# A change to a kernel

A Trainium2 kernel in raw Bass. Each change is traced through the code before it is run; then its result is given, and at the end why.

## The kernel

This version passes the check below. Parts that the changes do not touch are left out, as marked.

~~~python
import itertools
from contextlib import ExitStack
import concourse.bass as bass
from concourse import mybir
F32 = mybir.dt.float32
F32R = mybir.dt.float32r
BF16 = mybir.dt.bfloat16
I32 = mybir.dt.int32
ALU = mybir.AluOpType
ACT = mybir.ActivationFunctionType
AX = mybir.AxisListType
P = 128
class Ring:
    def __init__(self, banks, ready, emptied):
        self.banks, self.ready, self.emptied = banks, ready, emptied
        self.order, self.engine, self.nth, self.index = [], [], [], {}
        self.claimed = 0
    def add(self, name, engine):
        self.index[name] = len(self.order)
        self.nth.append(self.engine.count(engine) + 1)
        self.order.append(name)
        self.engine.append(engine)
    def bank(self, name):
        return self.banks[self.index[name] % len(self.banks)]
    def made(self, name):
        return self.ready, self.index[name] + 1
    def freed(self, name):
        k = self.index[name]
        return self.emptied[self.engine[k]], self.nth[k]
    def tenant(self, name):
        k = self.index[name]
        assert k == self.claimed, (name, self.order[self.claimed])
        self.claimed += 1
        return self.order[k - len(self.banks)] if k >= len(self.banks) else None
def spread(ap, axis, count):
    shape = list(ap.shape)
    return ap.unsqueeze(axis).broadcast_to(shape[:axis] + [count] + shape[axis:])
def decoder_layer(nc, x, ctx_in, Wh, bh, Wq, bq, Wk, bk, Wv, bv, beta, ln_w, ln_b, Wo, bo,
                  XWq, XWk, XWv, XWo, Xbo, gate_w, sh_gate, sh_up, sh_down, rt_gate, rt_up, rt_down,
                  r_scratch, routed, out):
    B, S, D = x.shape
    DE = ctx_in.shape[2]
    INNER = XWq.shape[1]
    DH = 64
    XH = INNER // DH
    AH = 16
    E, _, I = rt_gate.shape
    GB = 4
    NG = B // GB
    NC = 4
    NK = INNER // P
    EPS = 1e-5
    KVW = D + AH
    TOKENS = B * S
    ROW = 2 * D + 1
    REGION = TOKENS + P
    ROUND1 = (TOKENS - GB * S) // P - (E - 1)
    ROUND2 = TOKENS // P - ROUND1 + E - 1
    TILES = ROUND1 + ROUND2
    RING = 15
    assert S == P and D == P and NG == 8 and XH == 16 and NK == 8 and I == 2 * P
    ctx = ExitStack()
    with ctx:
        def sb(name, shape, dt=F32):
            return ctx.enter_context(nc.sbuf_tensor(name, shape, dt))
        def sem(name):
            return ctx.enter_context(nc.semaphore(name))
# ... lines 68 to 110 left out
        V = sb("V", [P, 2, INNER])
# ... lines 112 to 121 left out
        before = sb("before", [P, P], BF16)
# ... lines 123 to 147 left out
        upto = sb("upto", [1, E, E])
        tile_no = sb("tile_no", [1, ROUND1, E])
        tile_off = sb("tile_off", [1, ROUND1])
        cnt = sb("cnt", [1, E])
        over = sb("over", [1, E, TOKENS // P])
# ... lines 153 to 157 left out
        stride = sb("stride", [1, E])
        passed = sb("passed", [1, ROUND1, E])
        skipped = sb("skipped", [1, ROUND1, E])
        t_expert = sb("t_expert", [1, ROUND1])
        t_row = sb("t_row", [1, ROUND1])
        row_tab = sb("row_tab", [1, 2, ROUND1], I32)
        gu_tab = sb("gu_tab", [1, 2, ROUND1], I32)
        dn_tab = sb("dn_tab", [1, 2, ROUND1], I32)
        ends = list(itertools.accumulate([2 * GB * D, GB * (3 * D + AH), GB * D, GB * D, GB * D], initial=0))
        xin, hkv, attn, hw, hb = [s1_work[:, a:b] for a, b in zip(ends, ends[1:])]
# ... lines 168 to 177 left out
        rt_dn = kT[:].rearrange("p a k n -> p (a k n)")[:, 0:E * I // P * D]
        rec = prob[:].rearrange("p a n -> p (a n)")[:, 0:RING * ROW].rearrange("p (a b) -> p a b", a=RING)
        recT = oT[:, 0, 0:2 * P].rearrange("p (a b) -> p a b", a=2)
        tanh4 = oT[:, 0, 2 * P:2 * P + 3 * I].rearrange("p (a b) -> p a b", a=3)
        act4 = V[:, 0, 0:3 * I].rearrange("p (a b) -> p a b", a=3)
        w4 = [qT[:, 0].rearrange("p k n -> p (k n)")[:, 2 * I * r:2 * I * (r + 1)] for r in range(3)]
        yo = probT[:, 0, 0:RING * D].rearrange("p (a b) -> p a b", a=RING)
        EVEN = XH * S // ROW
        bank = [ctx.enter_context(nc.psum_tensor(f"bank{i}", [P, 512], F32)) for i in range(8)]
# ... lines 187 to 236 left out
        blank_in = sem("blank_rows_written")
        rec_in = [sem(f"tile_landed_{i}") for i in range(RING)]
        out_in = [sem(f"tile_written_{i}") for i in range(RING)]
        ft_ready = sem("tile_turned")
        ft_copied = sem("tile_turned_copied")
# ... lines 242 to 251 left out
        FIRST, LAST = -7, B
        S1_AT = [FIRST] + [GB * g - 6 for g in range(1, NG)]
        F_AT = [GB * g + GB for g in range(NG - 1)]
# ... lines 255 to 265 left out
        PE_F = {(1, 3): "turn h", (2, 0): "logits", (2, 2): "rank", (2, 1): "gate and up 0",
                (5, 0): "gate and up 1", (5, 1): "down"}
        ACT_F = {(1, 3): "copy h^T", (2, 0): "score", (2, 1): "tanh 0", (5, 0): "tanh 1"}
        DVE_F = {(1, 1): "normalise", (1, 3): "h^T low", (2, 0): "route", (2, 3): "rows", (2, 1): "activate 0",
                 (5, 0): "activate 1", (5, 1): "shared"}
        POOL_F = {(0, 3): "rstd", (2, 3): "record", (5, 2): "scatter 0", (5, 3): "scatter 1",
                  (6, 0): "scatter 2", (6, 1): "scatter 3"}
        L6 = F_AT[-1]
        LATE = {(L6, 3): ("normalise",), (L6 + 1, 0): ("turn h", "copy h^T", "h^T low"),
# ... lines 275 to 278 left out
        MOVED = {(NG - 2, step): beat for beat, steps_ in LATE.items() for step in steps_}
# ... lines 280 to 286 left out
        def steps_at(table_, starts, n, b):
            return [(g, step) for g, a in enumerate(starts) for (slot, beat), step in table_.items()
                    if MOVED.get((g, step), (a + slot, int(beat))) == (n, b)]
        PE_TAIL = {3: ["turn h"], 4: ["logits"], 5: ["gate and up 0"], 6: ["rank"], 7: ["gate and up 1"],
                   9: ["down"]}
        ACT_TAIL = {3: ["copy h^T"], 5: ["score", "tanh 0"], 7: ["tanh 1"]}
        DVE_TAIL = {2: ["normalise"], 3: ["h^T low"], 4: ["route"], 5: ["activate 0"], 6: ["rows"], 7: ["activate 1"],
                    9: ["shared"]}
        POOL_TAIL = {1: ["rstd"], 6: ["record"], 9: ["scatter 0"], 10: ["scatter 1"], 11: ["scatter 2"],
                     12: ["scatter 3"]}
        TABLE_STEPS = (7, 8, 10)
# ... lines 298 to 302 left out
        F_BANKS = {"turn h": [("h", "ffn")], "logits": [("l", "ffn")],
                   "gate and up 0": [("g0", "ffn"), ("u0", "ffn")], "rank": [("k", "ffn")],
                   "gate and up 1": [("g1", "ffn"), ("u1", "ffn")], "down": [("d", "ffn")]}
        EARLY_K = {(-5, 0): ((0, 0), (0, 1), (0, 2)), (-5, 1): ((0, 3), (1, 0)), (-5, 3): ((1, 1),),
                   (-4, 1): ((1, 2), (1, 3))}
        def qk_of(n, b):
            early = [("k", pair, i) for pair, i in EARLY_K.get((n, b), ())]
            part = "k" if n % 2 else "q"
            pair = (n + 3) // 2 if n % 2 else (n + 2) // 2
            return early + [(part, pair, b)] * ((2 if part == "k" else 0) <= pair < B // 2)
        def v_of(n, b):
            if (n, b) == (-4, 1):
                return [(0, 0), (0, 1)]
            return [(n + 1, b // 2)] * (b % 2 and 0 < n + 1 < B)
        def qk_engine(part, pair, i):
            return "act" if i % 2 or (part == "k" and pair < 2) else "dve"
        def live(m):
            return 0 <= m < B
# ... lines 321 to 351 left out
        def ffn_ring(g):
            return r2 if g == NG - 1 else r1
        CONSTS_FIRST = 3
        CONSTS_BIAS = CONSTS_FIRST + 3
        CONSTS_S1 = CONSTS_BIAS + D // AH
        CONSTS = CONSTS_S1 + 14
# ... lines 358 to 361 left out
        def load_one(engine, cell, top):
            return nc.values_load(cell, engines=[engine], min_val=0, max_val=top,
                                  skip_runtime_bounds_check_because="VectorE clamps the table on both sides")
        @block.sync
        def _(sp):
            def load_x(g):
                sp.dma_start(xin[:, g % 2], x[GB * g:GB * g + GB].rearrange("b s d -> s b d"))\
                    .then_inc(x_in[g % 2], 16)
            def load_ctx(g):
                sp.dma_start(ctx_nat[:], ctx_in[GB * g:GB * g + GB].rearrange("b s d -> s b d"))\
                    .then_inc(c_in, 16)
            bc = lambda v: v.partition_broadcast(P)
            load_x(0)
            sp.dma_start(rawkvh[:, 0:D], Wh).then_inc(w_in, 16)
            sp.dma_start(rawkvh[:, D:2 * D], Wk).then_inc(w_in, 16)
            sp.dma_start(rawkvh[:, 2 * D:], Wv).then_inc(w_in, 16)
            sp.dma_start(rawq1, Wq).then_inc(w_in, 16)
            sp.dma_start(bq_col[:], bq.rearrange("(p o) -> p o", o=1)).then_inc(bq_in, 16)
            load_ctx(0)
            sp.dma_start(rawk, XWk).then_inc(wx_in[0], 16)
            sp.dma_start(lnw_bc[:], bc(ln_w)).then_inc(wl_in, 16)
            sp.dma_start(lnb_bc[:], bc(ln_b)).then_inc(wl_in, 16)
            sp.dma_start(wo[:], Wo).then_inc(wo_in, 16)
            sp.dma_start(rawq, XWq).then_inc(wx_in[1], 16)
            sp.dma_start(bo_bc[:], bc(bo)).then_inc(wl_in, 16)
            sp.dma_start(xbo_bc[:], bc(Xbo)).then_inc(wl_in, 16)
            load_x(1)
            sp.dma_start(rawv, XWv).then_inc(wx_in[2], 16)
            sp.dma_start(xwo[:], XWo.rearrange("(j p) n -> p j n", p=P)).then_inc(xwo_in, 16)
            sp.dma_start(gate[:], gate_w).then_inc(wm_in, 16)
            sp.dma_start(rawgu[:, 0:I], sh_gate).then_inc(wm_in, 16)
            sp.dma_start(rawgu[:, I:], sh_up).then_inc(wm_in, 16)
            sp.dma_start(sh_dn[:], sh_down.rearrange("(k p) n -> p k n", p=P)).then_inc(wm_in, 16)
            sp.wait_ge(consts, CONSTS)
            for e in range(E + 1):
                sp.dma_start(routed[e * REGION:e * REGION + P, :], blank[:]).then_inc(blank_in, 16)
            for g in range(1, NG):
                sp.wait_ge(*r1.made((g - 1, 13)))
                load_ctx(g)
                if g + 1 < NG:
                    sp.wait_ge(x1_in, g)
                    load_x(g + 1)
            sp.wait_ge(*r1.made((NG - 1, 10)))
            sp.wait_ge(x1_in, NG)
            gu_v = rt_gu.rearrange("p (e c) -> p e c", e=E)
            sp.dma_start(gu_v[:, :, 0:I], rt_gate.rearrange("e h i -> h e i")).then_inc(wr_in, 16)
            sp.dma_start(gu_v[:, :, I:], rt_up.rearrange("e h i -> h e i")).then_inc(wr_in, 16)
            sp.wait_ge(s_ready, 4 * (B - 2))
            sp.dma_start(rt_dn.rearrange("p (k n) -> p k n", n=D),
                         rt_down.rearrange("e (k p) n -> p (e k) n", p=P)).then_inc(wr_in, 16)
            def load_tile(j):
                if j >= RING:
                    sp.wait_ge(out_in[j % RING], 16 * (j // RING))
                half, i = (0, j) if j < ROUND1 else (1, j - ROUND1)
                first_row = load_one(mybir.EngineType.SP, row_tab[0:1, half, i:i + 1], E * REGION)
                sp.dma_start(rec[:, j % RING, :], routed[bass.ds(first_row, P), :]).then_inc(rec_in[j % RING], 16)
            sp.wait_ge(*r1.made(("T", B - 2, NC - 1)))
            sp.wait_ge(table, TABLE_1)
            sp.wait_ge(blank_in, 16 * (E + 1))
            sp.wait_ge(routed_in[0], 16 * GB * (NG // 2))
            sp.wait_ge(routed_in[1], 16 * GB * (NG // 2 - 1))
            for j in range(ROUND1):
                if j == EVEN:
                    sp.wait_ge(*r1.made(("T", B - 1, NC - 1)))
                load_tile(j)
            sp.wait_ge(routed_in[1], 16 * GB * (NG // 2))
            sp.wait_ge(table, TABLE_2)
            for j in range(ROUND1, TILES):
                load_tile(j)
        @block.gpsimd
        def _(pool):
            def rstd_of(k, g):
                pool.wait_ge(stat_in[k], g + 1)
                nc.gpsimd.tensor_tensor(rstd[:, k], var_eps[:, k], neg_half[:], ALU.pow).then_inc(rstd_in[k], 1)
            def normalise(dst, src, k, c, g):
                pool.wait_ge(rstd_in[k], g + 1)
                nc.gpsimd.tensor_tensor(dst, src, spread(mv[:, k, :, 0], 2, D), ALU.subtract).then_inc(centred[c], 1)
                pool.wait_ge(centred[c], g)
                nc.gpsimd.tensor_tensor(dst, dst, spread(rstd[:, k], 2, D), ALU.mult).then_inc(normed[k], 1)
            def s1(g, step):
                if step == "rstd of x":
                    rstd_of(0, g)
                if step == "normalise x" and g > 0:
                    pool.wait_ge(*r1.made((g - 1, 12)))
                    normalise(xn[:], xin[:, g % 2], 0, 0, g)
                if step == "normalise x1" and g > 0:
                    normalise(x1n[:], x1[:], 2, 1, g)
                if step == "gate terms":
                    pool.wait_ge(*r1.freed((g, 4)))
                    nc.gpsimd.tensor_tensor(hw[:], hkv[:, :, 0:D], spread(lnw_bc[:], 1, GB), ALU.mult)
                    nc.gpsimd.tensor_tensor(hb[:], hkv[:, :, 0:D], spread(lnb_bc[:], 1, GB), ALU.mult)\
                        .then_inc(gate_in, 1)
                if step == "rstd of attention":
                    rstd_of(1, g)
                if step == "rstd of x1":
                    rstd_of(2, g)
                if step == "residual":
                    pool.wait_ge(x1_in, g + 1)
                    nc.gpsimd.tensor_tensor(x1b[:, g % 2], x1[:], spread(xbo_bc[:], 1, GB), ALU.add)\
                        .then_inc(x1b_in, 1)
            def ffn(g, step):
                if step == "rstd":
                    pool.wait_ge(x2_in, g + 1)
                    nc.gpsimd.tensor_tensor(rstd3[:], var3[:], neg_half[:], ALU.pow).then_inc(rstd3_in, 1)
                if step == "record":
                    if g >= 2:
                        pool.wait_ge(routed_in[g % 2], 16 * GB * (g // 2))
                    pool.wait_ge(score_in, g + 1)
                    nc.gpsimd.tensor_tensor(record[:, g % 2, :, 0:D], h3[:], spread(score[:, 1], 2, D), ALU.mult)\
                        .then_inc(rec_h, 1)
                    nc.gpsimd.iota(record[:, g % 2, :, 2 * D].bitcast(I32), [[S, GB]], base=GB * S * g,
                                   channel_multiplier=1).then_inc(rec_t, 1)
                if step.startswith("scatter"):
                    pool.wait_ge(rows_in, g + 1)
                    pool.wait_ge(rec_x, g + 1)
                    pool.wait_ge(rec_h, g + 1)
                    pool.wait_ge(rec_t, g + 1)
                    b = int(step[-1])
                    pool.indirect_dma_start(
                        routed, bass.IndirectOffsetOnAxis(ap=row_i[:, g % 2, b:b + 1], axis=0),
                        record[:, g % 2, b, :], None).then_inc(routed_in[g % 2], 16)
            def norm_probs(m, c):
                pool.wait_ge(rec_done, 2 * m + c // 2 + 1)
                cols = slice(c * NC * S, (c + 1) * NC * S)
                view = prob[:, m % 2, cols].rearrange("p (h k) -> p h k", k=S)
                nc.gpsimd.tensor_tensor(view, view, spread(rden[:, m % 2, c * NC:(c + 1) * NC], 2, S), ALU.mult)\
                    .then_inc(norm_done, 1)
            nc.gpsimd.memset(neg_half[:], -0.5).then_inc(consts, 1)
            nc.gpsimd.memset(ident[:], 0.0).then_inc(consts, 1)
            pool.wait_ge(consts, 2)
            nc.gpsimd.affine_select(out=ident[:], in_=ident[:], compare_op=ALU.not_equal, fill=1.0, base=0,
                                    pattern=[[-1, P]], channel_multiplier=1).then_inc(consts, 1)
            s1(0, "rstd of x")
            nc.gpsimd.memset(hkv[:, :, 3 * D:], 1.0).then_inc(consts, 1)
            nc.gpsimd.memset(head_mask[:], 0.0).then_inc(consts, 1)
            pool.wait_ge(wb_in, 16 * 4)
            nc.gpsimd.tensor_tensor(b_hkv[:, 0:D], b_hkv[:, 0:D], beta_bc[:], ALU.add).then_inc(consts, 1)
            hm = head_mask[:].rearrange("p (m h) -> p m h", h=AH)
            for d in range(D // AH):
                pool.wait_ge(consts, CONSTS_BIAS - 1 if d == 0 else CONSTS_BIAS + d)
                nc.gpsimd.affine_select(out=hm, in_=hm, compare_op=ALU.not_equal, fill=1.0, base=-AH * d,
                                        pattern=[[0, KVW // AH], [-1, AH]], channel_multiplier=1)\
                    .then_inc(consts, 1)
            pool.wait_ge(wl_in, 16 * 4)
            s1(0, "gate terms")
            nc.gpsimd.memset(before[:], 1.0).then_inc(consts, 1)
            pool.wait_ge(consts, CONSTS_S1 + 1)
            nc.gpsimd.affine_select(out=before[:], in_=before[:], compare_op=ALU.is_gt, fill=0.0, base=0,
                                    pattern=[[1, P]], channel_multiplier=-1).then_inc(consts, 1)
            nc.gpsimd.memset(ones16[:], 1.0).then_inc(consts, 1)
            ramp = dict(channel_multiplier=0, allow_small_or_imprecise_dtypes=True)
            nc.gpsimd.iota(expert_m[:], [[0, GB], [1, E]], base=-E, **ramp).then_inc(consts, 1)
            nc.gpsimd.iota(next_row[:], [[REGION, E]], base=P, **ramp).then_inc(consts, 1)
            nc.gpsimd.memset(blank[:, 0:2 * D], 0.0).then_inc(consts, 1)
            nc.gpsimd.iota(blank[:, 2 * D:].bitcast(I32), [[0, 1]], base=TOKENS, channel_multiplier=1)\
                .then_inc(consts, 1)
            s1(0, "rstd of attention")
            nc.gpsimd.iota(region[:], [[REGION, E]], base=P, **ramp).then_inc(consts, 1)
            nc.gpsimd.iota(steps[:], [[0, E], [P, TOKENS // P]], base=0, **ramp).then_inc(consts, 1)
            nc.gpsimd.iota(tile_no[:], [[1, ROUND1], [0, E]], base=0, **ramp).then_inc(consts, 1)
            nc.gpsimd.iota(tile_off[:], [[P, ROUND1]], base=0, **ramp).then_inc(consts, 1)
            nc.gpsimd.memset(taken[:], 0.0).then_inc(consts, 1)
            nc.gpsimd.memset(upto[:], 1.0).then_inc(consts, 1)
            pool.wait_ge(consts, CONSTS - 1)
            nc.gpsimd.affine_select(out=upto[:], in_=upto[:], compare_op=ALU.is_ge, fill=0.0, base=0,
                                    pattern=[[1, E], [-1, E]], channel_multiplier=0).then_inc(consts, 1)
            EARLY = ("rstd of x", "gate terms", "rstd of attention")
            for n in range(FIRST, B):
                for b in range(NC):
                    if b == 0 and live(n):
                        norm_probs(n, 2)
                        norm_probs(n, 3)
                    if b == 2 and live(n + 1):
                        norm_probs(n + 1, 0)
                        norm_probs(n + 1, 1)
                    for g, step in steps_at(POOL_S1, S1_AT, n, b):
                        if g > 0 or step not in EARLY:
                            s1(g, step)
                    for g, step in steps_at(POOL_F, F_AT, n, b):
                        ffn(g, step)
            def written(j):
                pool.wait_ge(out_in[j % RING], 16 * (j // RING + 1))
            def write_out(j):
                if 4 <= j <= ROUND1:
                    written(j - 4)
                if j == ROUND1:
                    for i in range(1, 4):
                        written(j - 4 + i)
                pool.wait_ge(y_done, j + 1)
                pool.indirect_dma_start(
                    out.rearrange("b s d -> (b s) d"),
                    bass.IndirectOffsetOnAxis(ap=rec[:, j % RING, 2 * D:].bitcast(I32), axis=0),
                    yo[:, j % RING, :], None, bounds_check=TOKENS - 1, oob_is_err=False)\
                    .then_inc(out_in[j % RING], 16)
            for j in range(TILES + 3):
                if 0 <= j - 3 < TILES:
                    write_out(j - 3)
                for step in POOL_TAIL.get(j, ()):
                    ffn(NG - 1, step)
            for j in range(TILES - RING, TILES):
                pool.wait_ge(out_in[j % RING], 16 * (j // RING + 1))
        @block.vector
        def _(dve):
            linked = [0]
            def link(ins):
                ins.then_inc(chain, 1)
                linked[0] += 1
                dve.wait_ge(chain, linked[0])
            def stats_of(k, src):
                for b in range(GB):
                    last = nc.vector.bn_stats(stats[:, k, b, :], src[:, b, :])
                link(last)
                for b in range(GB):
                    last = nc.vector.bn_aggr(mv[:, k, b, :], stats[:, k, b, :])
                link(last)
                nc.vector.tensor_scalar(var_eps[:, k], mv[:, k, :, 1], EPS, None, ALU.add).then_inc(stat_in[k], 1)
            def normalise_first(dst, src, k):
                dve.wait_ge(rstd_in[k], 1)
                for b in range(GB):
                    last = nc.vector.tensor_scalar(dst[:, b, :], src[:, b, :], mv[:, k, b, 0:1], rstd[:, k, b:b + 1],
                                                   ALU.subtract, ALU.mult)
                last.then_inc(normed[k], 1)
            def made(ring, name):
                dve.wait_ge(*ring.made(name))
                return ring.bank(name)
            def s1(g, step):
                if step == "stats of x":
                    dve.wait_ge(x_in[g % 2], 16 * (g // 2 + 1))
                    stats_of(0, xin[:, g % 2])
                    if g == 0:
                        dve.wait_ge(consts, CONSTS_FIRST)
                        normalise_first(xn, xin[:, 0], 0)
                        dve.wait_ge(w1_hi, 1)
                        nc.vector.tensor_tensor(wkvh_lo[:], rawkvh, wkvh_hi[:].bitcast(F32), ALU.subtract)
                        nc.vector.tensor_tensor(wq_lo[:], rawq1, wq_hi[:].bitcast(F32), ALU.subtract)\
                            .then_inc(w1_lo, 1)
                if step == "x^T low":
                    ps = made(r1, (g, 0))
                    dve.wait_ge(xT_hi, g + 1)
                    nc.vector.tensor_tensor(xnT_lo[:], ps[:], xnT_hi[:].bitcast(F32), ALU.subtract)\
                        .then_inc(r1.emptied["s1_dve"], 1)
                if step in ("first pair", "second pair"):
                    for u in ((1, 2) if step == "first pair" else (3, 4)):
                        ps = made(r1, (g, u))
                        if u == 1 and g > 0:
                            dve.wait_ge(gate_in, g)
                        nc.vector.tensor_tensor(hkv[:, u - 1, 0:3 * D], ps[:, 0:3 * D], b_hkv[:], ALU.add)\
                            .then_inc(r1.emptied["s1_dve"], 1)
                if step == "mask":
                    for u in (6, 7):
                        ps = made(r1, (g, u))
                        for j in range(2):
                            last = nc.vector.tensor_tensor(kvm[:, 2 * (u - 6) + j, :],
                                                           ps[:, j * KVW:(j + 1) * KVW], head_mask[:], ALU.mult)
                        last.then_inc(r1.emptied["s1_dve"], 1)
                if step == "attention":
                    for u in (8, 9):
                        ps = made(r1, (g, u))
                        v = ps[:, 0:2 * KVW].rearrange("p (b n) -> p b n", n=KVW)
# ... lines 621 to 672 left out
            def ffn(g, step):
                ring = ffn_ring(g)
                if step == "normalise":
                    dve.wait_ge(rstd3_in, g + 1)
                    for b in range(GB):
                        last = nc.vector.tensor_scalar(h3[:, b, :], x2[:, g % 2, b, :], mv3[:, g % 2, b, 0:1],
                                                       rstd3[:, b:b + 1], ALU.subtract, ALU.mult)
                    last.then_inc(h3_in, 1)
                if step == "h^T low":
                    ps = made(ring, (g, "h"))
                    dve.wait_ge(h3_hi, g + 1)
                    nc.vector.tensor_tensor(h3T_lo[:], ps[:], h3T_hi[:].bitcast(F32), ALU.subtract)\
                        .then_inc(ring.emptied["ffn"], 1)
                if step == "route":
                    ps = made(ring, (g, "l"))
                    lg = ps[:, 0:GB * E].rearrange("p (b e) -> p b e", e=E)
                    nc.vector.tensor_reduce(top[:], lg, AX.X, ALU.max).then_inc(top_in, 1)
                    dve.wait_ge(top_in, g + 1)
                    nc.vector.tensor_tensor(found[:], lg, spread(top[:], 2, E), ALU.is_equal)\
                        .then_inc(ring.emptied["ffn"], 1)
                    dve.wait_ge(*ring.freed((g, "l")))
                    link(nc.vector.tensor_tensor(found[:], found[:], expert_m[:], ALU.mult))
                    link(nc.vector.tensor_reduce(pick[:], found[:], AX.X, ALU.min))
                    nc.vector.tensor_tensor(onehot[:], expert_m[:], spread(pick[:], 2, E), ALU.is_equal)\
                        .then_inc(oh_in, 1)
                if step in ("activate 0", "activate 1"):
                    k = int(step[-1])
                    gps = ring.bank((g, f"g{k}"))
                    dve.wait_ge(tanh_in, 2 * g + k + 1)
                    nc.vector.scalar_tensor_tensor(out=act3[:, k, :], in0=act3[:, k, :], scalar=1.0, in1=gps[:],
                                                   op0=ALU.add, op1=ALU.mult).then_inc(ring.emptied["ffn"], 1)
                    ups = made(ring, (g, f"u{k}"))
                    dve.wait_ge(*ring.freed((g, f"g{k}")))
                    nc.vector.scalar_tensor_tensor(out=act3[:, k, :], in0=act3[:, k, :], scalar=0.5, in1=ups[:],
                                                   op0=ALU.mult, op1=ALU.mult).then_inc(ring.emptied["ffn"], 1)
                if step == "rows":
                    dve.wait_ge(score_t, g + 1)
                    nc.vector.tensor_scalar(score[:, 1, :], score[:, 0, :], 0.5, 0.5, ALU.mult, ALU.add)\
                        .then_inc(score_in, 1)
                    ps = made(ring, (g, "k"))
                    link(nc.vector.tensor_tensor(rank[:], ps[:, 0:GB * E].rearrange("p (b e) -> p b e", e=E),
                                                 spread(next_row[:], 1, GB), ALU.add))
                    nc.vector.tensor_tensor(next_row[:], ps[:, GB * E:GB * E + E], next_row[:], ALU.add)\
                        .then_inc(ring.emptied["ffn"], 1)
                    link(nc.vector.tensor_tensor(rank[:], rank[:], onehot[:], ALU.mult))
                    link(nc.vector.tensor_reduce(row_f[:], rank[:], AX.X, ALU.add))
                    if g >= 2:
                        dve.wait_ge(routed_in[g % 2], 16 * GB * (g // 2))
                    nc.vector.tensor_copy(row_i[:, g % 2, :], row_f[:]).then_inc(rows_in, 1)
                if step == "shared":
                    ps = made(ring, (g, "d"))
                    if g >= 2:
                        dve.wait_ge(routed_in[g % 2], 16 * GB * (g // 2))
                    nc.vector.tensor_tensor(record[:, g % 2, :, D:2 * D], ps[:].rearrange("p (b n) -> p b n", n=D),
                                            x2[:, g % 2], ALU.add).then_inc(ring.emptied["ffn"], 1)
                    dve.wait_ge(*ring.freed((g, "d")))
                    dve.sem_inc(rec_x, 1)
            def row_max(m, c):
                dve.wait_ge(s_ready, NC * m + c + 1)
                nc.vector.tensor_reduce(mneg[:, m % 2, c * NC:(c + 1) * NC],
                                        score_bank[c][:].rearrange("p (h k) -> p h k", k=S), AX.X, ALU.max,
                                        negate=True).then_inc(max_done, 1)
            def reciprocal(m, j):
                dve.wait_ge(exp_done, NC * m + 2 * j + 2)
                cols = slice(8 * j, 8 * j + 8)
                nc.vector.reciprocal(rden[:, m % 2, cols], den[:, m % 2, cols]).then_inc(rec_done, 1)
            def empty_qk(part, pair, i):
                ps = made(r1, (part, pair, i))
                dst = qT if part == "q" else kT
                nc.vector.tensor_copy(dst[:, pair % 2, 2 * i:2 * i + 2, :],
                                      ps[:].rearrange("p (k n) -> p k n", k=2)).then_inc(r1.emptied["dve"], 1)
            def empty_v(m, half):
                ps = made(r1, ("v", m, half))
                nc.vector.tensor_copy(V[:, m % 2, half * 512:(half + 1) * 512], ps[:])\
                    .then_inc(r1.emptied["dve"], 1)
            def residual(m):
                g, b = m // GB, m % GB
                ps = made(r1, ("out", m))
                dve.wait_ge(x1b_in, g + 1)
                nc.vector.tensor_tensor(x2[:, g % 2, b, :], ps[:, 0:D], x1b[:, g % 2, b, :], ALU.add)\
                    .then_inc(r1.emptied["dve"], 1)
                dve.wait_ge(*r1.freed(("out", m)))
                link(nc.vector.bn_stats(st3[:, b, :], x2[:, g % 2, b, :]))
                link(nc.vector.bn_aggr(mv3[:, g % 2, b, :], st3[:, b, :]))
                if b == GB - 1:
                    nc.vector.tensor_scalar(var3[:], mv3[:, g % 2, :, 1], EPS, None, ALU.add).then_inc(x2_in, 1)
            entries = [0]
            def entry(ins):
                ins.then_inc(table, 1)
                entries[0] += 1
                dve.wait_ge(table, entries[0])
# ... lines 764 to 790 left out
            def first_table():
                nc.vector.tensor_copy(first[:, 0:E], region[:])
                nc.vector.memset(first[:, E:], float(E * REGION))
                nc.vector.memset(stride[:], float(REGION))
                entry(nc.vector.scalar_tensor_tensor(out=cnt[:], in0=next_row[0:1, :], scalar=-float(P),
                                                     in1=region[:], op0=ALU.add, op1=ALU.subtract))
                count_tiles(ROUND1, ALU.is_ge)
            def fill_first_table():
                entry(nc.vector.tensor_scalar(taken[:, 1:], tiles_to[:], float(ROUND1), None, ALU.min))
                fill_table(0, ROUND1)
                entry(nc.vector.tensor_tensor(cnt[:], taken[:, 1:], taken[:, 0:E], ALU.subtract))
                entry(nc.vector.scalar_tensor_tensor(out=first[:, 0:E], in0=cnt[:], scalar=float(P), in1=region[:],
                                                     op0=ALU.mult, op1=ALU.add))
                assert entries[0] == TABLE_1
            def second_table(third):
                if third == 0:
                    entry(nc.vector.tensor_tensor(cnt[:], next_row[0:1, :], first[:, 0:E], ALU.subtract))
                if third == 1:
                    count_tiles(ROUND2, ALU.is_gt)
                if third == 2:
                    fill_table(1, ROUND2)
                    assert entries[0] == TABLE_2
# ... lines 813 to 869 left out
            def activate(j):
                dve.wait_ge(gu_tanh, j + 1)
                ps = gu_bank[j % 3]
                nc.vector.scalar_tensor_tensor(out=act4[:, j % 3], in0=tanh4[:, j % 3], scalar=1.0, in1=ps[:, 0:I],
                                               op0=ALU.add, op1=ALU.mult).then_inc(act_half, 1)
                dve.wait_ge(act_half, j + 1)
                nc.vector.scalar_tensor_tensor(out=act4[:, j % 3], in0=act4[:, j % 3], scalar=0.5,
                                               in1=ps[:, I:2 * I], op0=ALU.mult, op1=ALU.mult)\
                    .then_inc(act_done, 1)
            def finish(j):
                dve.wait_ge(dn_ready, j + 1)
                nc.vector.tensor_tensor(yo[:, j % RING, :], down_bank[j % 2][:, 0:D], rec[:, j % RING, D:2 * D],
                                        ALU.add).then_inc(y_done, 1)
            for j in range(TILES + 3):
                if j == 1:
                    residual(B - 1)
                if 0 <= j - 3 < TILES:
                    finish(j - 3)
                if 0 <= j - 1 < TILES:
                    activate(j - 1)
                for step in DVE_TAIL.get(j, ()):
# ... lines 891 to 896 left out
        def _(act):
            def made(ring, name):
                act.wait_ge(*ring.made(name))
                return ring.bank(name)
            def s1(g, step):
                if step == "copy x^T":
                    nc.scalar.copy(xnT_hi[:], made(r1, (g, 0))[:]).then_inc(xT_hi, 1)
                if step == "sigmoids":
                    act.wait_ge(*r1.freed((g, 4)))
                    nc.scalar.activation(hkv[:, :, D:2 * D], hkv[:, :, D:2 * D], ACT.Sigmoid).then_inc(k_sig, 1)
                    ps = made(r1, (g, 5))
                    if g == 0:
                        act.wait_ge(bq_in, 16)
                    nc.scalar.activation(qsT[:], ps[:], ACT.Sigmoid, bias=bq_col[:]).then_inc(r1.emptied["s1_act"], 1)
                if step == "copy gated^T":
                    nc.scalar.copy(gT[:], made(r1, (g, 10))[:]).then_inc(r1.emptied["s1_act"], 1)
                if step == "context high":
                    nc.scalar.copy(ctxT_hi[:, g % 2], made(r1, (g, 13))[0:DE, :]).then_inc(hi_in[0], 1)
                if step == "x1^T high":
                    nc.scalar.copy(xn2T_hi[:, g % 2], made(r1, (g, 12))[:]).then_inc(hi_in[1], 1)
            def ffn(g, step):
                ring = ffn_ring(g)
                if step == "copy h^T":
                    nc.scalar.copy(h3T_hi[:], made(ring, (g, "h"))[:])
                    nc.scalar.copy(h3T[:], ring.bank((g, "h"))[:]).then_inc(h3_hi, 1)
                if step == "score":
                    act.wait_ge(top_in, g + 1)
                    nc.scalar.activation(score[:, 0, :], top[:], ACT.Tanh, scale=0.5).then_inc(score_t, 1)
                if step in ("tanh 0", "tanh 1"):
                    k = int(step[-1])
                    ps = made(ring, (g, f"g{k}"))
                    nc.scalar.activation(act3[:, k, :], ps[:], ACT.Tanh, scale=0.5).then_inc(tanh_in, 1)
            def exp_chunk(m, c):
                act.wait_ge(max_done, NC * m + c + 1)
                for i in range(NC):
                    p = c * NC + i
                    last = nc.scalar.activation(prob[:, m % 2, p * S:(p + 1) * S],
                                                score_bank[c][:, i * S:(i + 1) * S], ACT.Exp, bias=mneg[:, m % 2, p:p + 1],
                                                accum_out=den[:, m % 2, p:p + 1])
                last.then_inc(exp_done, 1)
            def empty_T(m, c):
                nc.scalar.copy(probT[:, m % 2, c * 512:(c + 1) * 512], made(r1, ("T", m, c))[:])\
                    .then_inc(r1.emptied["act"], 1)
            def empty_PV(m, j):
                nc.scalar.copy(oT[:, m % 2, j * 512:(j + 1) * 512], made(r1, ("PV", m, j))[:])\
                    .then_inc(r1.emptied["act"], 1)
            def empty_v(m, half):
                nc.scalar.copy(V[:, m % 2, half * 512:(half + 1) * 512], made(r1, ("v", m, half))[:])\
                    .then_inc(r1.emptied["act"], 1)
            def empty_qk(part, pair, i):
                ps = made(r1, (part, pair, i))
                dst = qT if part == "q" else kT
                nc.scalar.copy(dst[:, pair % 2, 2 * i:2 * i + 2, :],
                               ps[:].rearrange("p (k n) -> p k n", k=2)).then_inc(r1.emptied["act"], 1)
# ... lines 951 to 1000 left out
            def weights_of(j):
                if j == ROUND1:
                    act.wait_ge(table, TABLE_2)
                half, i = (0, j) if j < ROUND1 else (1, j - ROUND1)
                return load_one(mybir.EngineType.Activation, gu_tab[0:1, half, i:i + 1], (E - 1) * 2 * I)
            held = {}
            def copy_weights(j):
                if j >= 3:
                    act.wait_ge(gu_ready, j - 2)
                nc.scalar.copy(w4[j % 3], rt_gu[:, bass.ds(held.pop(j), 2 * I)])
                if j + 1 < TILES:
                    held[j + 1] = weights_of(j + 1)
            act.wait_ge(table, TABLE_1)
# ... lines 1014 to 1018 left out
            empty_PV(B - 1, 1)
            for j in range(TILES + 3):
                if j < TILES:
                    act.wait_ge(ft_ready, j + 1)
                    nc.scalar.copy(recT[:, j % 2], bank[0][:, 0:P]).then_inc(ft_copied, 1)
                if j + 1 < TILES:
                    copy_weights(j + 1)
                if 0 <= j - 1 < TILES:
                    act.wait_ge(gu_ready, j)
                    nc.scalar.activation(tanh4[:, (j - 1) % 3], gu_bank[(j - 1) % 3][:, 0:I], ACT.Tanh,
# ... lines 1029 to 1032 left out
        def _(pe):
            def claim(ring, name):
                tenant = ring.tenant(name)
                if tenant is not None:
                    pe.wait_ge(*ring.freed(tenant))
                return ring.bank(name)
            def product3(ps, w_hi_, w_lo_, t_hi, t_lo):
                pe.matmul(ps, w_hi_, t_hi, start=True, stop=False)
                pe.matmul(ps, w_hi_, t_lo, start=False, stop=False)
                return pe.matmul(ps, w_lo_, t_hi, start=False, stop=True)
            def two_of_three(ps, w_hi_, t_hi, low_w=None, low_t=None, start=True):
                pe.matmul(ps, w_hi_, t_hi, start=start, stop=False)
                if low_w is not None:
                    pe.matmul(ps, low_w, t_hi, start=False, stop=False)
                else:
                    pe.matmul(ps, w_hi_, low_t, start=False, stop=False)
            def third(ps, w_, t_, stop=True):
                return pe.matmul(ps, w_, t_, start=False, stop=stop)
            def turned(ring, g, u, src, wide=D):
                ps = claim(ring, (g, u))
                for b in range(GB):
                    last = pe.transpose(ps[0:wide, b * S:(b + 1) * S], src[:, b, 0:wide], ident[:])
                last.then_inc(ring.ready, 1)
            def s1(g, step):
                if step == "turn x":
                    pe.wait_ge(normed[0], g + 1)
                    turned(r1, g, 0, xn)
                if step == "project first pair":
                    pe.wait_ge(xT_hi, g + 1)
                    held = [(u, claim(r1, (g, u))[:, 0:3 * D], slice((u - 1) * S, u * S)) for u in (1, 2)]
                    for u, ps, cols in held:
                        two_of_three(ps, xnT_hi[:, cols], wkvh_hi[:], low_t=wkvh_lo[:])
                    pe.wait_ge(*r1.freed((g, 0)))
                    for u, ps, cols in held:
                        third(ps, xnT_lo[:, cols], wkvh_hi[:]).then_inc(r1.ready, 1)
                if step == "project second pair":
                    for u in (3, 4):
                        ps = claim(r1, (g, u))
                        product3(ps[:, 0:3 * D], xnT_hi[:, (u - 1) * S:u * S], xnT_lo[:, (u - 1) * S:u * S], wkvh_hi[:],
                                 wkvh_lo[:]).then_inc(r1.ready, 1)
                if step == "project q":
                    product3(claim(r1, (g, 5))[:], wq_hi[:], wq_lo[:], xnT_hi[:], xnT_lo[:]).then_inc(r1.ready, 1)
                if step == "k^T v":
                    pe.wait_ge(k_sig, g + 1)
                    for u in (6, 7):
                        ps = claim(r1, (g, u))
                        for j in range(2):
                            b = 2 * (u - 6) + j
                            last = pe.matmul(ps[:, j * KVW:(j + 1) * KVW], hkv[:, b, D:2 * D], hkv[:, b, 2 * D:],
                                             start=True, stop=True)
                        last.then_inc(r1.ready, 1)
                if step == "q k^T v":
                    pe.wait_ge(*r1.freed((g, 5)))
                    for u in (8, 9):
                        ps = claim(r1, (g, u))
                        pe.wait_ge(*r1.freed((g, u - 2)))
                        for j in range(2):
                            b = 2 * (u - 8) + j
                            last = pe.matmul(ps[:, j * KVW:(j + 1) * KVW], qsT[:, b * S:(b + 1) * S], kvm[:, b, :],
                                             start=True, stop=True)
                        last.then_inc(r1.ready, 1)
                if step == "turn gated":
                    pe.wait_ge(normed[1], g + 1)
                    turned(r1, g, 10, attn)
                if step == "output":
                    ps = claim(r1, (g, 11))
                    pe.wait_ge(*r1.freed((g, 10)))
                    if g == 0:
                        pe.wait_ge(wo_in, 16)
                    for b in range(GB):
                        last = pe.matmul(ps[:, b * D:(b + 1) * D], gT[:, b * S:(b + 1) * S], wo[:],
                                         start=True, stop=True)
                    last.then_inc(r1.ready, 1)
                if step == "turn context":
                    pe.wait_ge(c_in, 16 * (g + 1))
                    turned(r1, g, 13, ctx_nat, DE)
                if step == "turn x1":
                    pe.wait_ge(normed[2], g + 1)
                    turned(r1, g, 12, x1n)
            def ffn(g, step):
                ring = ffn_ring(g)
                if step == "turn h":
                    pe.wait_ge(h3_in, g + 1)
                    turned(ring, g, "h", h3)
                if step == "logits":
                    ps = claim(ring, (g, "l"))
                    pe.wait_ge(h3_hi, g + 1)
                    if g == 0:
                        pe.wait_ge(wm_lo, 1)
                    for b in range(GB):
                        last = pe.matmul(ps[:, b * E:(b + 1) * E], h3T[:, b * S:(b + 1) * S], gate[:],
                                         start=True, stop=True)
                    last.then_inc(ring.ready, 1)
                if step in ("gate and up 0", "gate and up 1"):
                    k = int(step[-1])
                    pe.wait_ge(*ring.freed((g, "h")))
                    for name, c0 in ((f"g{k}", k * P), (f"u{k}", I + k * P)):
                        product3(claim(ring, (g, name))[:], sh_gu_hi[:, c0:c0 + P], sh_gu_lo[:, c0:c0 + P], h3T_hi[:],
                                 h3T_lo[:]).then_inc(ring.ready, 1)
                if step == "rank":
                    ps = claim(ring, (g, "k"))
                    pe.wait_ge(oh_in, g + 1)
                    pe.matmul(ps[:, 0:GB * E], before[:], onehot[:].rearrange("p b e -> p (b e)"),
                              start=True, stop=False)
                    for b in range(1, GB):
                        for c in range(b):
                            last = pe.matmul(ps[:, b * E:(b + 1) * E], ones16[:], onehot[:, c, :],
                                             start=False, stop=(b == GB - 1 and c == b - 1))
                    for b in range(GB):
                        last = pe.matmul(ps[:, GB * E:GB * E + E], ones16[:], onehot[:, b, :],
                                         start=(b == 0), stop=(b == GB - 1))
                    last.then_inc(ring.ready, 1)
                if step == "down":
                    ps = claim(ring, (g, "d"))
                    pe.wait_ge(*ring.freed((g, "u1")))
                    for b in range(GB):
                        for k in range(I // P):
                            last = pe.matmul(ps[:, b * D:(b + 1) * D], act3[:, k, b * S:(b + 1) * S], sh_dn[:, k, :],
                                             start=(k == 0), stop=(k == I // P - 1))
                    last.then_inc(ring.ready, 1)
# ... lines 1153 to 1168 left out
            def turn_probs(m, c):
                ps = claim(r1, ("T", m, c))
                pe.wait_ge(norm_done, NC * m + c + 1)
                for i in range(NC):
                    p = c * NC + i
                    last = pe.transpose(ps[:, i * S:(i + 1) * S], prob[:, m % 2, p * S:(p + 1) * S], ident[:])
                last.then_inc(r1.ready, 1)
            def prob_v(m, j):
                ps = claim(r1, ("PV", m, j))
                pe.wait_ge(*r1.freed(("v", m, j)))
                pe.wait_ge(*r1.freed(("T", m, 2 * j + 1)))
                for i in range(4):
                    for half in range(2):
                        h, p = 8 * j + 2 * i + half, (2 * j + half) * NC + i
                        last = pe.matmul(ps[DH * half:DH * half + DH, i * S:(i + 1) * S],
                                         V[:, m % 2, h * DH:(h + 1) * DH], probT[:, m % 2, p * S:(p + 1) * S],
                                         start=True, stop=True)
                last.then_inc(r1.ready, 1)
            def out_product(m):
                ps = claim(r1, ("out", m))
                pe.wait_ge(*r1.freed(("PV", m, 1)))
                if m == 0:
                    pe.wait_ge(xwo_in, 16)
                for k in range(NK):
                    last = pe.matmul(ps[:, 0:D], oT[:, m % 2, k * S:(k + 1) * S], xwo[:, k, :],
                                     start=(k == 0), stop=(k == NK - 1))
                last.then_inc(r1.ready, 1)
            def make_qk(part, pair, i):
                ps = claim(r1, (part, pair, i))
                g = pair // 2
                cols = slice((pair % 2) * 2 * S, (pair % 2) * 2 * S + 2 * S)
                if part == "q":
                    w_hi_, w_lo_, t_hi, t_lo = xwq_hi, xwq_lo, xn2T_hi[:, g % 2, cols], xn2T_lo[:, g % 2, cols]
                else:
                    w_hi_, w_lo_, t_hi, t_lo = xwk_hi, xwk_lo, ctxT_hi[:, g % 2, cols], ctxT_lo[:, g % 2, cols]
                halves = [(slice((2 * i + c) * P, (2 * i + c + 1) * P), ps[:, c * 2 * S:(c + 1) * 2 * S])
                          for c in range(2)]
                if i == 0:
                    pe.wait_ge(hi_in[1 if part == "q" else 0], g + 1)
                    if pair == 0:
                        pe.wait_ge(w_lo, 1 if part == "k" else 2)
                    for c, (w, dst) in enumerate(halves):
                        two_of_three(dst, w_hi_[:, w], t_hi, low_w=w_lo_[:, w], start=(c == 0))
                    pe.wait_ge(*r1.freed((g, 12 if part == "q" else 13)))
                    for c, (w, dst) in enumerate(halves):
                        last = third(dst, w_hi_[:, w], t_lo, stop=(c == 1))
                else:
                    for w, dst in halves:
                        last = product3(dst, w_hi_[:, w], w_lo_[:, w], t_hi, t_lo)
                last.then_inc(r1.ready, 1)
            def make_v(m, half):
                ps = claim(r1, ("v", m, half))
                g, b = m // GB, m % GB
                keys, cols = slice(b * S, (b + 1) * S), slice(half * 512, (half + 1) * 512)
                if m == 0:
                    pe.wait_ge(*r1.freed((g, 13)))
                    pe.wait_ge(w_lo, 3)
                product3(ps[:], ctxT_hi[:, g % 2, keys], ctxT_lo[:, g % 2, keys], xwv_hi[:, cols], xwv_lo[:, cols])\
                    .then_inc(r1.ready, 1)
            def stay_awake(count):
                for _ in range(count):
                    pe.matmul(bank[0][:, 0:P], ident[:], ident[:], start=True, stop=True)
            pe.wait_ge(consts, CONSTS_FIRST)
            stay_awake(22)
            for n in range(FIRST, B):
                for b in range(NC):
                    if (n, b) == (-7, 3):
                        stay_awake(3)
                    if (n, b) == (-6, 2):
                        stay_awake(2)
                    if (n, b) == (-4, 2):
                        stay_awake(9)
                    if live(n):
                        turn_probs(n, b)
                    for m, half in v_of(n, b):
                        make_v(m, half)
                    for piece in qk_of(n, b):
                        make_qk(*piece)
                    for g, step in steps_at(PE_F, F_AT, n, b):
                        if step == "gate and up 1":
                            ffn(g, step)
                    if b == 0 and live(n + 1):
                        scores(n + 1, 0)
                        scores(n + 1, 1)
                    if b == 0 and live(n - 1):
                        prob_v(n - 1, 0)
                        prob_v(n - 1, 1)
                    if b == 2 and live(n - 1):
                        out_product(n - 1)
                    for g, step in steps_at(PE_S1, S1_AT, n, b):
                        if g == 0 and step == "project first pair":
                            pe.wait_ge(w1_lo, 1)
                        s1(g, step)
                    for g, step in steps_at(PE_F, F_AT, n, b):
                        if step != "gate and up 1":
                            ffn(g, step)
            def vacate(name):
                pe.wait_ge(*r1.freed(name))
            def weights_of(j):
                half, i = (0, j) if j < ROUND1 else (1, j - ROUND1)
                return load_one(mybir.EngineType.PE, dn_tab[0:1, half, i:i + 1], (E - 1) * I)
            held = {}
            prob_v(B - 1, 0)
            prob_v(B - 1, 1)
            pe.wait_ge(table, TABLE_1)
            pe.wait_ge(wr_in, 16 * 3)
            for j in range(TILES + 3):
                if j == 1:
                    out_product(B - 1)
                if j < TILES:
                    pe.wait_ge(rec_in[j % RING], 16 * (j // RING + 1))
                    if j > 0:
                        pe.wait_ge(ft_copied, j)
                    pe.transpose(bank[0][:, 0:P], rec[:, j % RING, 0:D], ident[:]).then_inc(ft_ready, 1)
                if 0 <= j - 1 < TILES:
                    if j == 1:
                        pe.wait_ge(exp_done, NC * B)
                    if j == TILES:
                        pe.wait_ge(ft_copied, j)
                    for c in range(2 * I // P):
                        last = pe.matmul(gu_bank[(j - 1) % 3][:, c * P:(c + 1) * P], w4[(j - 1) % 3][:, c * P:(c + 1) * P],
                                         recT[:, (j - 1) % 2], start=True, stop=True)
                    last.then_inc(gu_ready, 1)
                if j < TILES:
                    if j == ROUND1:
                        pe.wait_ge(table, TABLE_2)
                    held[j] = weights_of(j)
                if 0 <= j - 3 < TILES:
                    e = held.pop(j - 3)
                    pe.wait_ge(act_done, j - 2)
# ... lines 1299 to 1309 left out
_INS = ['x', 'ctx_768', 'L0_attn_Wh', 'L0_attn_bh', 'L0_attn_Wq', 'L0_attn_bq', 'L0_attn_Wk', 'L0_attn_bk',
# ... lines 1311 to 1313 left out
def kernel(**inputs):
# ... lines 1315 to 1320 left out
    for name in _INS:
        a = _np.ascontiguousarray(inputs[name])
        arrays[f"in_{name}_dram"] = a
        args.append(nc.dram_tensor(f"in_{name}_dram", a.shape, _mybir.dt.from_np(a.dtype), kind="ExternalInput").ap())
# ... lines 1325 to 1328 left out
    r_scratch = nc.dram_tensor("r_scratch", (batch, heads * tokens), f32, kind="Internal").ap()
    routed = nc.dram_tensor("routed", (experts * (batch * tokens + 128) + 128, 2 * width + 1), f32,
                            kind="Internal").ap()
    out = nc.dram_tensor("out_0_dram", (batch, tokens, width), f32, kind="ExternalOutput").ap()
# ... lines 1333 to 1336 left out
~~~

## The check

Each version is built for the chip and then run in the instruction-level simulator with its race detector on. The run must end, and the outputs must be finite and agree with the reference within bounds. A version can fail by a data race, a semaphore race, a deadlock, NaN or inf, wrong values, a read of memory that it has not written, or a refusal by the build. The simulator fills memory that was never written with NaN and refuses most reads of bytes that still belong to an earlier tile. The race detector takes semaphore waits and drains, with what follows from them, as order. Queue order serves between TensorE's matmuls and transposes, except in the row-tile case below; on another engine it does not order a compute instruction's write after an earlier compute instruction's read, whatever the distance. It also counts as data races, when nothing orders them, two engines on one PSUM bank and 32-partition quadrant, reads included; two matmuls from different row tiles of one tiling mode into one bank and quadrant; and two Pool instructions in which different Q7 cores both read or both write the same 16 partitions, the cores being counted from each operand's start partition. A wait on an engine's compute instruction covers its earlier compute instructions. Most reads of SBUF or PSUM bytes last written under another tensor's name are refused, padding included.

## Change 1, to the kernel above

~~~diff
--- before.py
+++ after.py
@@ -428,6 +428,8 @@
             sp.wait_ge(table, TABLE_2)
             for j in range(ROUND1, TILES):
                 load_tile(j)
+            for j in range(TILES - RING, TILES):
+                sp.wait_ge(out_in[j % RING], 16 * (j // RING + 1))
         @block.gpsimd
         def _(pool):
             def rstd_of(k, g):
@@ -539,14 +541,7 @@
                             s1(g, step)
                     for g, step in steps_at(POOL_F, F_AT, n, b):
                         ffn(g, step)
-            def written(j):
-                pool.wait_ge(out_in[j % RING], 16 * (j // RING + 1))
             def write_out(j):
-                if 4 <= j <= ROUND1:
-                    written(j - 4)
-                if j == ROUND1:
-                    for i in range(1, 4):
-                        written(j - 4 + i)
                 pool.wait_ge(y_done, j + 1)
                 pool.indirect_dma_start(
                     out.rearrange("b s d -> (b s) d"),
@@ -558,8 +553,6 @@
                     write_out(j - 3)
                 for step in POOL_TAIL.get(j, ()):
                     ffn(NG - 1, step)
-            for j in range(TILES - RING, TILES):
-                pool.wait_ge(out_in[j % RING], 16 * (j // RING + 1))
         @block.vector
         def _(dve):
             linked = [0]
~~~

### Trace

1. The hunks, in order.
   - SP: after the round-2 `load_tile` loop, 15 waits on `out_in[j % RING]` for the last RING tiles.
   - Pool: `written` and its calls inside `write_out` go (for j in 4..ROUND1 a wait on tile j-4, at j == ROUND1 also on tiles ROUND1-3..ROUND1-1). The scatters into `out` stay.
   - Pool: the 15 closing waits on `out_in` go. No buffer, bank, shape or index changes.

2. SP closing waits. For j in TILES-15..TILES-1 the target is `16 * (j // RING + 1)`, and each `write_out` does `.then_inc(out_in[j % RING], 16)`. Fifteen consecutive j cover each semaphore once, at its final value. Can SP block work that these need? All loads were issued before them, so no cycle forms. The kernel still ends after the last scatters; the closing waits merely moved engine.

3. Semaphore counts. Can tile j+15's increment meet a wait meant for tile j? `load_tile(j)` for j >= 15 waits `out_in[j % RING] >= 16 * (j // RING)`, before the load that leads to scatter j. Load 15 waits 16 on semaphore 0, load 30 waits 32. Scatter 15 cannot increment before its own load: PE waits `rec_in`, then recT, gate/up, `act_done`, down, `dn_ready`, `finish`, `y_done`. Two increments of one semaphore are therefore never in flight together. This closes.

4. Reuse of `rec` and `yo`. Scatter j reads `yo[:, j % RING, :]` and the index column of `rec`. `load_tile(j+15)` waits for scatter j, and `finish(j+15)` follows that load through the chain above. Pool's waits were not needed here.

5. Order among scatters into `out`. Before the change, at j = ROUND1 Pool had waited on tiles 0..ROUND1-1: j-4 at each of 4..ROUND1, then the three others. So every round-2 scatter followed all round-1 writes. What remains is `pool.wait_ge(y_done, j + 1)`: PE waits `rec_in` of tile j+3 before the down product of tile j, and SP waited for scatter j-12 before that load, so scatter j follows scatters 0..j-12 at most. One Pool queue is no substitute: the Trainium skill, on DMA, says that two DMAs through one engine are not ordered and that the completion semaphore is the ordering available.

6. Do round-1 and round-2 tiles write common rows of `out`? Each tile loads P rows, `routed[bass.ds(first_row, P), :]`, and scatters to the token numbers in column 2*D. Round 1 takes full tiles (`count_tiles(ROUND1, ALU.is_ge)`), from region base P + e*REGION. Round 2 takes remainders (`cnt = next_row - first`, `ALU.is_gt`). The addresses come from `fill_table` and `count_tiles`, partly left out. Printed layout: the blanks, with tokens from TOKENS up that the bounds check drops, lie only in the P rows before each region's first record, `routed[e * REGION:e * REGION + P, :]`, and at E*REGION. Rows past `next_row` are never written. A partial tile starting at `first` would read unwritten rows, so a valid partial tile must reach backwards: over blanks for an expert with no tile taken in round 1, over rows already taken in round 1 otherwise. Those tokens are then scattered twice. The full wait set exactly at j = ROUND1 fits that overlap.

7. Does step 5's remaining order cover the overlap? B = 32 and S = 128 give TOKENS = 4096 and ROUND1 = 28-(E-1). E is not printed; for illustration E = 8 gives ROUND1 = 21, ROUND2 = 18, TILES = 39. With tiles taken expert by expert and some 4 full tiles per expert, scatter 21 follows scatters 0..9 and may repeat rows of tile 3: ordered. An expert taken at the end of round 1 has its last tile near 20, and its remainder near j = 26, which follows only scatters 0..14. Tile 20 and tile 26 then write the same `out` rows with nothing between. A middle round-1 trip, j = 10, repeats no earlier row.

8. Values and capacity. Both writes of a repeated token compute from the same record and expert, so values would agree: the fault is a race, not a wrong number. More scatters may be queued, but loads cap them at 15, which round 2 already allowed.

9. Weighing. Steps 2 to 4 and 8 close. Step 7 leaves a write-after-write on DRAM `out` between a late round-1 scatter and the remainder of the same expert, unordered whatever the timing if the tiles overlap as the blank layout implies. The hidden table lines are the remaining doubt. The forecast is a data race.

Verdict before the run: it fails with a data race (chance of passing: 20 in 100).

### Result

The version failed with a data race.

~~~text
RaceCondition: Single-core race (core 0)
WRITE(out_0_dram) without proper synchronization with prior op WRITE(out_0_dram) that updates tile_written_3 to 32, but this WRITE only waited on tile_written_3 >= 16. Both are SDMA packets (numbered per (queue, engine) ring, over the whole run, in the order their producers registered them): prior is packet #50 on SWDGE queue 0 (qPoolDynamic) engine 13; current is packet #60 on SWDGE queue 0 (qPoolDynamic) engine 0: different SDMA engines of one queue, and nothing but a waited semaphore orders packets across engines. Remedy: wait the earlier DMA's semaphore before issuing the later one, or kee [cut]
Prior Instruction I-1287 :  PL DMACopy out=[dt.float32@out_0_dram_set:[[128, 4096], [1, 128]]] in=[dt.float32@probT_set+384:[[4096, 128], [1, 128]], dt.int32@prob_set+1027:[[4096, 128], [1, 1]], R[Pool_val_4095_1285]] queue=qPoolDynamic mode=Copy oob_is_err=False cce_op=AluOpType.bypass single_packet=False ant_dge_precooked=False  update:S[tile_written_3]+=16
Current Instruction I-1327 :  PL DMACopy out=[dt.float32@out_0_dram_set:[[128, 4096], [1, 128]]] in=[dt.float32@probT_set+1664:[[4096, 128], [1, 128]], dt.int32@prob_set+3597:[[4096, 128], [1, 1]], R[Pool_val_4095_1325]] queue=qPoolDynamic mode=Copy oob_is_err=False cce_op=AluOpType.bypass single_packet=False ant_dge_precooked=False  update:S[tile_written_13]+=16
~~~

## Trying a fix

Step 7 found this fault. Prior, `tile_written_3` to 32, is scatter 18; current, `tile_written_13` at `probT_set+1664`, is scatter 28. The wait reached 16, scatter 3's count. The message is cut at its remedy. Pool needs round 1's full counts before scatter ROUND1.

~~~diff
--- before.py
+++ after.py
@@ -543,4 +543,7 @@
                         ffn(g, step)
             def write_out(j):
+                if j == ROUND1:
+                    for i in range(ROUND1 - RING, ROUND1):
+                        pool.wait_ge(out_in[i % RING], 16 * (i // RING + 1))
                 pool.wait_ge(y_done, j + 1)
                 pool.indirect_dma_start(
~~~

Fifteen consecutive tiles cover every `out_in` semaphore at its final round-1 count, so earlier scatters are covered too. Later increments are issued by Pool after these waits, so no count is ambiguous. The round-1 scatters waited for are issued before the waits, so no cycle forms. The lag-four waits stay out; round-1 tiles are likely disjoint, being full ones. The remaining risk is an overlap inside round 1, which the left-out table lines decide. Chance of passing: 92 in 100.

The patched version passed the check.

The run confirms that ordering every round-1 scatter before scatter ROUND1 removes the race, and that the check needs no lag-four waits; it was not run on a chip. The patch cures the fault. It gives up the overlap between late round-1 scatters and the first round-2 scatters, and puts part of Pool's waiting back. That round-1 tiles are disjoint stays a guess at left-out table lines.

## Why change 1 failed

The rule is in the Trainium skill's DMA page: sharing a queue or an engine does not order a DMA's write after an earlier DMA's write; the ordering a kernel author has is the completion semaphore. Before the change, Pool's `written` calls up to j == ROUND1 covered every round-1 tile, so all round-2 scatters followed them. SP's wait for tile j-15 protects the reuse of a slot, not the rows of `out`.

On a chip the order is equally unguaranteed. If both tiles apply one expert to one record, the bytes likely agree and the output survives; the printed lines do not settle this, and it was not run.

The trace in hindsight. Step 7 decided it, with step 5: a late round-1 tile stays open beside a round-2 scatter. The reported pair, 18 and 28, has the form of the illustrated pair 20 and 26. The recounts hold: 21-12 = 9, 26-12 = 14, and at E = 8 ROUND1 is 28-7 = 21 and TILES 39.

Step 6 rested on the left-out table lines, and step 7 on an assumed E and an assumed tile order. The result settles the doubt of step 9: the detector found two unordered writes into `out`. That the patched version passes fits scatter 18 being a round-1 tile and scatter 28 a round-2 one. Step 8's equal values were not tested on their own. No second fault showed.

To carry over. When completion waits between DMAs are removed or moved to another engine, work out which earlier DMAs each later one still follows, and check whether one outside that set can write bytes that the later one reads or writes. For indirect scatters, those are the destination rows that both can name.
